# A change to a kernel

A Trainium2 kernel in Tile for eight cores. Each change is traced through the code before it is run; then its result is given, and at the end why.

## The inputs

From the reference program:

~~~python
kernel_name = 'mk_conv_seq_d1_conv_nchw256_150d15'
_drawn_inputs = setup_float32
def setup_float32(seed: int = 0):
    np.random.seed(seed)
    _w = jnp.asarray
    def _rec_inputs():
        import jax
        import jax.numpy as jnp
        _gk = jax.random.key(0)
        x = -7.109e-05 + 0.9999 * jax.random.normal(jax.random.fold_in(_gk, 1), (4, 256, 256, 256), jnp.float32)
        return x
    x = _rec_inputs()
    def _L0_conv_setup():
        import jax, jax.numpy as jnp
        from jax import lax
        import numpy as np
        K = 3
        def _hamming2d():
            return jnp.asarray(np.outer(np.hamming(K), np.hamming(K)), dtype=jnp.float32)
        key = jax.random.key(0)
        k1, k2, k3 = jax.random.split(key, 3)
        B, C, H, W = (4, 256, 256, 256)
        comp = 64
        x = jax.random.normal(k1, (B, C, H, W), dtype=jnp.float32)
        w_comp = jax.random.normal(k2, (comp, C), dtype=jnp.float32) * np.sqrt(2.0 / (C + comp))
        w_gen = jax.random.normal(k3, (K * K, comp, 3, 3), dtype=jnp.float32) * 0.001
        b_gen = jnp.zeros((K * K,), dtype=jnp.float32)
        return {'x': x, 'w_comp': w_comp, 'w_gen': w_gen, 'b_gen': b_gen}
    _L0_conv_all = _L0_conv_setup()
    _L0_conv_in = {k: v for k, v in _L0_conv_all.items() if k in ('w_comp', 'w_gen', 'b_gen', )}
    del _L0_conv_all
    return {
        "x": x,
        "L0_conv_w_comp": _L0_conv_in["w_comp"],
        "L0_conv_w_gen": _L0_conv_in["w_gen"],
        "L0_conv_b_gen": _L0_conv_in["b_gen"],
    }
def setup_float32(seed=0):
    import zlib
    import numpy as np
    out = dict(_drawn_inputs(seed))
    spreads = {'L0_conv_b_gen': (0.0, 0.8)}
    factors = {'L0_conv_w_comp': 8.0, 'L0_conv_w_gen': 8.0}
    for name, (base, spread) in spreads.items():
        noise = np.random.default_rng([zlib.crc32(name.encode()), seed]).standard_normal(out[name].shape)
        drawn = base * np.exp(spread * noise) if base else spread * noise
        out[name] = jnp.asarray(drawn.astype(out[name].dtype))
    for name, factor in factors.items():
        out[name] = (out[name] * factor).astype(out[name].dtype)
    return out
def setup_inputs():
    return {k: jnp.asarray(v).astype(jnp.bfloat16) for k, v in setup_float32(0).items()}
~~~

## The kernel

This version passes the check below.

~~~python
import numpy as np
import ml_dtypes
import concourse.bass as bass
from concourse import mybir
from concourse.libnrt import (
    PhysicalAddress,
    get_dma_mask_from_physical,
    logical_to_physical_core_id,
)
BF = mybir.dt.bfloat16
F32 = mybir.dt.float32
ALU = mybir.AluOpType
ACTF = mybir.ActivationFunctionType
POOL = mybir.EngineType.Pool
H = W = 256
NB = 4
NW = 7
NS = 2
TR, TC = 4, 16
HR, HC = TR + 2, TC + 2
NPX = HR * HC
NT = W // TC
HI = [57 * i % 256 for i in range(9)]
KI = [(9 * h) // 256 for h in HI]
STRIPS = 9 * NB
LROWS = 44
PLANE = LROWS * W
ZW = W + 2
ZU = 69
def input_shard_spec():
    return {}
def _tables():
    zt = np.zeros((128, 8, ZU + 128), np.float32)
    for c in range(8):
        for k in range(9):
            zt[c * 9 + k, c, ZU + (k // 3) * HC + k % 3] = -1.0
    pick = np.zeros((128, 3, 9), np.float32)
    for ky in range(3):
        for kx in range(3):
            for k in range(9):
                p = (ky * 3 + kx) * 9 + k
                pick[p, kx, k] = 1.0
    win = np.hamming(3)
    ham = np.tile(np.outer(win, win).astype(np.float32).reshape(1, 9), (128, 1))
    wrap = np.ones((8, 128, 2), np.float32)
    wrap[1, :, 0] = 0.0
    wrap[7, :, 1] = 0.0
    return zt, pick, ham, wrap
def _low8(mask):
    out = n = 0
    for i in range(16):
        if mask >> i & 1 and n < 8:
            out |= 1 << i
            n += 1
    return out
def _root(arm):
    phys = logical_to_physical_core_id(
        arm.logical - arm.logical % 8, arm.node_id_4, trn_type="TRN2"
    )
    return (
        PhysicalAddress.from_phys(phys, node_id=arm.node_id_4),
        get_dma_mask_from_physical(int(arm) % 128, phys),
    )
def _merge(*jobs):
    live = [[g, 0, n] for g, n in jobs]
    while live:
        job = min(live, key=lambda j: (j[1] + 0.5) / j[2])
        try:
            next(job[0])
            job[1] += 1
        except StopIteration:
            live.remove(job)
        yield
def _chain(*gens):
    for g in gens:
        yield from g
def _run(g):
    for _ in g:
        pass
def kernel(tc, ins, outs):
    nc = tc.nc
    x, out = ins["x"], outs[0]
    wcomp, wgen, bgen = ins["L0_conv_w_comp"], ins["L0_conv_w_gen"], ins["L0_conv_b_gen"]
    zt_np, pick_np, ham_np, wrap_np = _tables()
    eye_np = np.eye(128, dtype=np.float32)
    cat = np.concatenate(
        [eye_np, pick_np.reshape(128, 27), zt_np.reshape(128, -1)], axis=1
    )
    t_cat = nc.inline_tensor(cat.astype(ml_dtypes.bfloat16), name="tcat")
    t_ham = nc.inline_tensor(ham_np, name="tham")
    t_wrap = nc.inline_tensor(wrap_np, name="twrap")
    pid = nc.partition_id()
    xr = x.rearrange("b (h p) r w -> b p h (r w)", h=2)
    orr = out.rearrange("b (h p) r w -> b p h (r w)", h=2)
    planes = [tc.dram_tile([10 * PLANE], BF, name=f"planes{b}") for b in range(NB)]
    with (
        tc.sbuf_pool(name="const", bufs=1) as cp,
        tc.sbuf_pool(name="xin", bufs=3) as xp,
        tc.sbuf_pool(name="work", bufs=2) as wp,
        tc.sbuf_pool(name="xts", bufs=4) as xtp,
        tc.sbuf_pool(name="stage", bufs=3) as sp,
        tc.sbuf_pool(name="tmp", bufs=2) as tp,
        tc.psum_pool(name="pa", bufs=3) as pap,
        tc.psum_pool(name="po", bufs=2) as pop,
        tc.psum_pool(name="p1", bufs=1) as p1,
    ):
        wc = cp.tile([64, 256], BF, name="wc")
        nc.scalar.dma_start(out=wc[:], in_=wcomp[:, :])
        wg = cp.tile([64, 9, 9], BF, name="wg")
        nc.scalar.dma_start(out=wg[:], in_=wgen.rearrange("k o y x -> o k (y x)"))
        consts = cp.tile([128, cat.shape[1]], BF, name="consts")
        n0 = 128 + 27
        nc.scalar.dma_start(out=consts[:, 0:n0], in_=t_cat[:, 0:n0])
        wrapm = cp.tile([128, 2], F32, name="wrapm")
        nc.scalar.dma_start(
            out=wrapm[:],
            in_=t_wrap[bass.ds(pid, 1)].rearrange("o p s -> (o p) s"),
        )
        bias = cp.tile([128, 9], BF, name="bias")
        nc.scalar.dma_start(
            out=bias[:], in_=bgen.rearrange("(o k) -> o k", o=1).to_broadcast([128, 9])
        )
        hamt = cp.tile([128, 9], F32, name="hamt")
        nc.scalar.dma_start(out=hamt[:], in_=t_ham[:, :])
        nc.scalar.dma_start(out=consts[:, n0:], in_=t_cat[:, n0:])
        ident = consts[:, 0:128]
        pick = consts[:, 128:n0].rearrange("p (a k) -> p a k", a=3)
        seltab = consts[:, n0:].rearrange("p (c u) -> p c u", c=8)
        xsb = [cp.tile([128, 2 * HR * W + 2], BF, name=f"xs{i}") for i in range(3)]
        kab = [cp.tile([128, TC, 9], BF, name=f"ka{i}") for i in range(2)]
        xt = [cp.tile([128, 2, NT * NPX + 32], BF, name=f"xt{i}") for i in range(2)]
        zsh = [cp.tile([128, 8 * ZW + 2], BF, name=f"zsh{i}") for i in range(2)]
        zs = cp.tile([128, 48, ZW], BF, name="zs")
        wz = cp.tile([128, 2, 128], BF, name="wz")
        nc.vector.memset(wz[:, :, 81:128], 0.0)
        nc.vector.memset(zs[:, :, W:], 0.0)
        for t in zsh:
            nc.vector.memset(t[:, 0:2], 0.0)
        for t in xt:
            nc.vector.memset(t[:, :, NT * NPX :], 0.0)
        for t in xsb:
            nc.vector.memset(t[:, 0:1], 0.0)
            nc.vector.memset(t[:, 2 * HR * W + 1 :], 0.0)
        for h in range(2):
            pw = p1.tile([128, 81], F32, name="ps")
            nc.tensor.matmul(
                pw[:],
                wc[:, h * 128 : (h + 1) * 128],
                wg[:].rearrange("o k t -> o t k"),
                start=True,
                stop=True,
            )
            nc.vector.tensor_copy(wz[:, h, 0:81], pw[:])
        ring = cp.tile([128, NW, NS, 2048], BF, name="ring")
        count = {"c": 0, "s": 0, "z": 0}
        def evac(flag, dst, src):
            if flag:
                nc.scalar.copy(dst, src)
            else:
                nc.vector.tensor_copy(dst, src)
        def zrows(xtile, n, idx):
            for r0 in range(0, n, 2):
                m = min(2, n - r0)
                pz = pap.tile([128, 2, W], F32, name="pa")
                for h in range(2):
                    nc.tensor.matmul(
                        pz[:, 0:m, :],
                        wz[:, h, :],
                        xtile[:, h, r0 * W : (r0 + m) * W],
                        start=h == 0,
                        stop=h == 1,
                    )
                count["z"] += 1
                evac(True, zs[0:81, idx + r0 : idx + r0 + m, 0:W], pz[0:81, 0:m, :])
                yield
        def shift(eng, idx, n):
            t = zsh[count["c"] % 2]
            count["c"] += 1
            for ky in range(3):
                eng.dma_start(
                    out=t[27 * ky : 27 * ky + 27, 2 : 2 + n * ZW],
                    in_=zs[27 * ky : 27 * ky + 27, idx + ky : idx + ky + n, :].rearrange(
                        "p r w -> p (r w)"
                    ),
                )
            return t
        def softmax(eng, t, n, dst):
            ng = 2 * n
            shp = [128, ng, 9]
            pl = p1.tile(shp, F32, name="pl")
            nc.tensor.matmul(
                pl[:], ident, bias[:].unsqueeze(1).to_broadcast(shp), start=True, stop=False,
                skip_group_check=True,
            )
            for g in range(ng):
                f0 = 1 + (g // 2) * ZW + (g % 2) * 128
                for kx in range(3):
                    nc.tensor.matmul(
                        pl[:, g, :],
                        t[0:81, f0 + kx : f0 + kx + 128],
                        pick[0:81, kx, :],
                        start=False,
                        stop=(g == ng - 1 and kx == 2),
                        skip_group_check=True,
                    )
                if g % 4 == 3:
                    yield
            mx = tp.tile([128, ng], F32, name="mx")
            nc.vector.tensor_reduce(mx[:], pl[:], mybir.AxisListType.X, ALU.max)
            e = tp.tile(shp, F32, name="e")
            nc.vector.tensor_tensor(
                e[:], pl[:], mx[:].unsqueeze(2).to_broadcast(shp), ALU.subtract
            )
            yield
            nc.scalar.activation(e[:], e[:], ACTF.Exp)
            yield
            s1 = tp.tile([128, ng], F32, name="s1")
            nc.vector.tensor_reduce(s1[:], e[:], mybir.AxisListType.X, ALU.add)
            nc.vector.reciprocal(s1[:], s1[:])
            sm = tp.tile([128, n // 4, 9, 8], BF, name="sm")
            nc.vector.tensor_tensor(
                sm[:].rearrange("p a k g -> p a g k"),
                e[:].rearrange("p (a g) k -> p a g k", g=8),
                s1[:]
                .rearrange("p (a g) -> p a g", g=8)
                .unsqueeze(3)
                .to_broadcast([128, n // 4, 8, 9]),
                ALU.mult,
            )
            yield
            pt = p1.tile([72, n // 4, 128], F32, name="ps")
            for a in range(n // 4):
                nc.tensor.matmul(
                    pt[:, a, :],
                    sm[:, a].rearrange("p k g -> p (k g)"),
                    ident,
                    start=True,
                    stop=True,
                )
            st = tp.tile([72, n // 4, 128], BF, name="st")
            nc.scalar.copy(st[:], pt[:])
            for a in range(n // 4):
                eng.dma_start(out=dst(a), in_=st[:, a, :])
            yield
        def plane_ap(b, slot, row):
            d = planes[b]
            return bass.AP(
                tensor=d.tensor,
                offset=d.offset + slot * PLANE + row * W,
                ap=[[PLANE, 9], [128, 8], [1, 128]],
            )
        def tiles(xs, s, res):
            xtile = xt[s]
            base = xs[:, 0:1]
            pitch = NT * NPX + 32
            for h in range(2):
                nc.vector.tensor_copy(
                    xtile[:, h, 0 : NT * NPX].rearrange("p (t r c) -> p t r c", t=NT, r=HR),
                    bass.AP(
                        tensor=base.tensor,
                        offset=base.offset + h * HR * W,
                        ap=[list(base.ap[0]), [TC, NT], [W, HR], [1, HC]],
                    ),
                )
            nc.vector.tensor_copy(
                bass.AP(
                    tensor=xtile[:].tensor,
                    offset=xtile[:].offset,
                    ap=[
                        list(xtile[:].ap[0]),
                        [pitch, 2],
                        [HC, HR],
                        [(NT - 1) * NPX + HC - 1, 2],
                    ],
                ),
                bass.AP(
                    tensor=base.tensor,
                    offset=base.offset + 2,
                    ap=[list(base.ap[0]), [HR * W, 2], [W, HR], [W - 3, 2]],
                ),
            )
            xT = xtp.tile([128, NT, 256], BF, name="xT")
            res.append(xT)
            yield
            for g in range(NT // 2):
                pa = pap.tile([128, 2, 256], F32, name="pa")
                for i in range(2):
                    t = 2 * g + i
                    for h in range(2):
                        nc.tensor.matmul(
                            pa[:, i, h * 128 : (h + 1) * 128],
                            xtile[:, h, t * NPX : t * NPX + 128],
                            ident,
                            start=True,
                            stop=True,
                        )
                evac(g % 4 != 3, xT[0:NPX, 2 * g : 2 * g + 2, :], pa[0:NPX])
                yield
        def weights(ka, res):
            shp = [128, TC, 9]
            kr = tp.tile(shp, F32, name="kr")
            nc.vector.tensor_tensor(
                kr[:], ka[:], hamt[:].unsqueeze(1).to_broadcast(shp), ALU.mult
            )
            s2 = tp.tile([128, TC], F32, name="s2")
            nc.vector.tensor_reduce(s2[:], kr[:], mybir.AxisListType.X, ALU.add)
            nc.vector.tensor_scalar(s2[:], s2[:], 1e-8, None, ALU.add)
            yield
            nc.vector.reciprocal(s2[:], s2[:])
            kn = tp.tile(shp, BF, name="kn")
            nc.vector.tensor_tensor(
                kn[:], kr[:], s2[:].unsqueeze(2).to_broadcast(shp), ALU.mult
            )
            nc.vector.tensor_scalar(kn[:, :, 4], kn[:, :, 4], 2.0, None, ALU.subtract)
            yield
            pt = p1.tile([72, 2, 128], F32, name="ps")
            for a in range(2):
                nc.tensor.matmul(
                    pt[:, a, :],
                    kn[:, 8 * a : 8 * a + 8, :].rearrange("p c k -> p (c k)"),
                    ident,
                    start=True,
                    stop=True,
                )
            kt = tp.tile([72, 2, 128], BF, name="kt")
            nc.vector.tensor_copy(kt[:], pt[:])
            res.append(kt)
            yield
        def combine(xts, kts, emit):
            kt = kts[0]
            kb = wp.tile([128, 2, NT, 64], BF, name="kb")
            for r in range(TR):
                pk = p1.tile([128, TC, 2, NT], F32, name="pk")
                for c in range(TC):
                    off = ZU - (r * HC + c)
                    nc.tensor.matmul(
                        pk[:, c],
                        seltab[0:72, c % 8, off : off + 128],
                        kt[:, c // 8, :].rearrange("p (s r t) -> p s r t", s=2, r=TR)[
                            :, :, r, :
                        ],
                        start=True,
                        stop=True,
                    )
                evac(
                    r % 2,
                    kb[0:NPX, :, :, r * TC : (r + 1) * TC].rearrange("p s t c -> p c s t"),
                    pk[0:NPX],
                )
                yield
            for s in range(2):
                o = sp.tile([128, 2, TR, W], BF, name="o")
                for h in range(2):
                    for g in range(2):
                        po = pop.tile([128, 8, 64], F32, name="po")
                        for i in range(8):
                            t = 8 * g + i
                            nc.tensor.matmul(
                                po[:, i, :],
                                xts[s][0:NPX, t, h * 128 : (h + 1) * 128],
                                kb[0:NPX, s, t, :],
                                start=True,
                                stop=True,
                            )
                        dst = o[:, h, :, g * 128 : (g + 1) * 128].rearrange(
                            "p r (t c) -> p t r c", t=8
                        )
                        evac(h == 0 and g == 0, dst, po[:].rearrange("p t (r c) -> p t r c", r=TR))
                        yield
                emit(s, o)
        with tc.collective(
            replica_groups=[list(range(8))],
            shared_outs=[ring[:]],
            sems=(NW + 1) * NS,
        ) as c:
            recv = [[c.sems[w * NS + s] for s in range(NS)] for w in range(NW)]
            cred = c.sems[NW * NS :]
            c.wait_entry_barrier(synchronizes=[ring[:]])
            with tc.If(pid == 0) as cmp:
                for t in kab:
                    nc.gpsimd.memset(t[:], 0.0)
                nc.gpsimd.memset(zs[:, 5:7, :], 0.0)
                def part1(b):
                    eng = nc.sync
                    xa = xp.tile([128, 2, 8 * W], BF, name="x1")
                    eng.dma_start(out=xa[:, :, 0 : 5 * W], in_=xr[b, :, :, 251 * W : 256 * W])
                    xb = xp.tile([128, 2, 8 * W], BF, name="x1")
                    eng.dma_start(out=xb[:], in_=xr[b, :, :, 0 : 8 * W])
                    xc = xp.tile([128, 2, 8 * W], BF, name="x1")
                    eng.dma_start(out=xc[:, :, 0:W], in_=xr[b, :, :, 8 * W : 9 * W])
                    yield from zrows(xa, 5, 0)
                    yield from zrows(xb, 8, 7)
                    yield from zrows(xc, 1, 15)
                    eng = nc.scalar
                    t0 = shift(eng, 0, 4)
                    t1 = shift(eng, 6, 8)
                    yield from softmax(eng, t0, 4, lambda a: plane_ap(b, 1, 0))
                    yield from softmax(eng, t1, 8, lambda a: plane_ap(b, 0, 4 + 4 * a))
                def where(j, s, u):
                    n = 4 * j + 2 * s + u
                    return n // 4, n % 4, 28 + 57 * (n % 4)
                def prep(j, xts, kts):
                    eng = nc.gpsimd
                    ka = kab[j % 2]
                    for s in range(2):
                        xs = xsb[count["s"] % 3]
                        count["s"] += 1
                        for u in range(2):
                            b, i, h0 = where(j, s, u)
                            eng.dma_start(
                                out=xs[:, 1 : 1 + 2 * HR * W].rearrange(
                                    "p (h f) -> p h f", h=2
                                )[:, :, 3 * u * W : (3 * u + 3) * W],
                                in_=xr[b, :, :, (h0 - 1) * W : (h0 + 2) * W],
                            )
                            lo = (2 * i + 1) * PLANE + i * W
                            q = 64 * s + 3 * NT * u
                            eng.dma_start(
                                out=ka[q : q + NT].rearrange("p c k -> p (c k)"),
                                in_=planes[b][lo : lo + 9 * W].rearrange("(p f) -> p f", p=NT),
                            )
                        yield from tiles(xs, s, xts)
                    yield from weights(ka, kts)
                def own(j):
                    xts, kts = [], []
                    yield from prep(j, xts, kts)
                    def emit(s, o):
                        for u in range(2):
                            b, i, h0 = where(j, s, u)
                            nc.gpsimd.dma_start(
                                out=orr[b, :, :, h0 * W : (h0 + 1) * W], in_=o[:, :, 3 * u, :]
                            )
                    yield from combine(xts, kts, emit)
                def rounds():
                    for k in range(STRIPS):
                        for w in range(NW):
                            b, h0 = k // 9, 4 * w + HI[k % 9]
                            slot = ring[:, w, k % NS]
                            c.wait_inc(recv[w][k % NS], 8, acquire=[slot])
                            nc.sync.dma_start(
                                out=orr[b, :, :, h0 * W : (h0 + TR) * W],
                                in_=slot.rearrange("p (h f) -> p h f", h=2),
                            )
                        if k + NS < STRIPS:
                            c.remote_sem_update_broadcast(
                                cred[k % NS], release=[ring[:, :, k % NS]]
                            )
                            c.wait_inc(cred[k % NS], 2, block_collective=True)
                        yield
                with tc.manual_schedule(engines={mybir.EngineType.SP, POOL}):
                    _run(part1(0))
                    _run(_merge((own(0), 32), (part1(1), 24)))
                    _run(_merge((own(1), 32), (part1(2), 24)))
                    _run(_merge((own(2), 32), (part1(3), 24)))
                    _run(_merge((own(3), 32), (rounds(), 160)))
            with cmp.Else():
                eng = nc.sync
                m = eng.snap((pid + 6) % 7)
                r36 = eng.snap(m * 36)
                x1 = {}
                calc = {}
                def get(name):
                    if name not in calc:
                        if name == "last":
                            nx = eng.snap((m + 1) % 7)
                            v = eng.snap(nx * 36 + 4 * ((nx + 6) // 7))
                        elif name == "prev":
                            v = eng.snap((m * 36 + 255) % 256)
                        elif name == "wrapo":
                            v = nc.scalar.snap((1 - ((pid + 6) % 7) // 6) * PLANE)
                        elif name == "top":
                            v = eng.snap((m * 4 + 2 * ((6 - m) // 6) + 255) % 256)
                        else:
                            v = eng.snap((m * 4 + (HI[4] + 4) - 2 * (m // 6)) % 256)
                        calc[name] = v
                    return calc[name]
                def load1(b, u):
                    if u > 6 or (b, u) in x1:
                        return
                    xa = xp.tile([128, 2, 8 * W], BF, name="x1")
                    row, n = (
                        (get("prev"), 1)
                        if u == 0
                        else (get("last"), 5) if u == 6 else (r36 + 8 * (u - 1), 8)
                    )
                    eng.dma_start(
                        out=xa[:, :, 0 : n * W], in_=xr[b, :, :, bass.ds(row * W, n * W)]
                    )
                    x1[b, u] = (xa, n)
                def zunit(b, u):
                    xa, n = x1[b, u]
                    yield from zrows(xa, n, 0 if u == 0 else 43 if u == 6 else 8 * u - 7)
                    if u == 0:
                        nc.vector.tensor_scalar(
                            zs[0:81, 0, 0:W], zs[0:81, 0, 0:W], wrapm[0:81, 0:1], None, ALU.mult
                        )
                    if u == 6:
                        for d, f in ((41, 43), (42, 40)):
                            nc.vector.tensor_scalar(
                                zs[0:81, d, 0:W],
                                zs[0:81, f, 0:W],
                                wrapm[0:81, 1:2],
                                None,
                                ALU.mult,
                            )
                def write(b, ch):
                    if ch < 5:
                        return lambda a: plane_ap(b, 1, 8 * ch + 4 * a)
                    def dst(a):
                        d = planes[b][bass.ds(get("wrapo") + 40 * W, 8 * PLANE + 4 * W)]
                        return bass.AP(
                            tensor=d.tensor,
                            offset=d.offset,
                            ap=[[PLANE, 9], [128, 8], [1, 128]],
                        )
                    return dst
                shifted = {}
                def piece(b, v):
                    load1(b, v + 2)
                    jobs = []
                    if v <= 6:
                        jobs.append((zunit(b, v), 4))
                    if v >= 3:
                        ch = v - 3
                        n = 8 if ch < 5 else 4
                        jobs.append((softmax(nc.scalar, shifted.pop(ch), n, write(b, ch)), n // 2 + 4))
                    yield from _merge(*jobs)
                    if 2 <= v <= 7:
                        shifted[v - 2] = shift(nc.scalar, *((8 * (v - 2), 8) if v < 7 else (42, 4)))
                def pieces(lst):
                    for b, v in lst:
                        if v == 0:
                            load1(b, 0)
                            load1(b, 1)
                        yield from piece(b, v)
                def loadx(p):
                    xss = []
                    for s in range(2):
                        k = 2 * p + s
                        b, i = k // 9, k % 9
                        xs = xsb[count["s"] % 3]
                        count["s"] += 1
                        xv = xs[:, 1 : 1 + 2 * HR * W].rearrange("p (h f) -> p h f", h=2)
                        lo = 1 if i == 0 else 0
                        hi = 5 if i == 4 else 6
                        eng.dma_start(
                            out=xv[:, :, lo * W : hi * W],
                            in_=xr[
                                b,
                                :,
                                :,
                                bass.ds(m * (4 * W) + (HI[i] - 1 + lo) * W, (hi - lo) * W),
                            ],
                        )
                        if i == 0:
                            eng.dma_start(
                                out=xv[:, :, 0:W], in_=xr[b, :, :, bass.ds(get("top") * W, W)]
                            )
                        if i == 4:
                            eng.dma_start(
                                out=xv[:, :, 5 * W :],
                                in_=xr[b, :, :, bass.ds(get("bot") * W, W)],
                            )
                        xss.append(xs)
                    return xss
                def loadk(p):
                    ka = kab[p % 2]
                    for s in range(2):
                        k = 2 * p + s
                        b, i = k // 9, k % 9
                        o0 = (KI[i] + 1) * PLANE + i * W
                        eng.dma_start(
                            out=ka[64 * s : 64 * s + 64].rearrange("p c k -> p (c k)"),
                            in_=planes[b][o0 : o0 + 36 * W].rearrange("(p f) -> p f", p=64),
                        )
                    return ka
                def emitter(p):
                    def emit(s, o):
                        k = 2 * p + s
                        if k >= NS:
                            c.wait_inc(cred[k % NS], 2, block_collective=True)
                        for arm in tc.SwitchCoreId([POOL], n=128):
                            r = arm.logical % 8
                            if r:
                                pa, mask = _root(arm)
                                c.remote_dma(
                                    ring[:, r - 1, k % NS],
                                    o[:].rearrange("p h r w -> p (h r w)"),
                                    remote_sem=recv[r - 1][k % NS],
                                    pid=pa.pnc,
                                    routing_id=pa.rid,
                                    dma_engine_mask=_low8(mask),
                                )
                    return emit
                with tc.manual_schedule(engines={mybir.EngineType.SP}):
                    load1(0, 1)
                    load1(0, 0)
                    load1(0, 2)
                    xss = {}
                    def first(xts):
                        xss[0] = loadx(0)
                        for s in range(2):
                            yield from tiles(xss[0][s], s, xts)
                    st = {0: ([], [])}
                    _run(_merge((pieces([(0, v) for v in range(6)]), 44)))
                    _run(
                        _merge((pieces([(0, v) for v in range(6, 9)]), 22), (first(st[0][0]), 18))
                    )
                    _run(weights(loadk(0), st[0][1]))
                    xss[1] = loadx(1)
                    slots = {}
                    for b, (lo, hi) in ((1, (0, 3)), (2, (3, 8)), (3, (8, 12))):
                        for v in range(9):
                            slots.setdefault(lo + v * (hi - lo) // 9, []).append((b, v))
                    def prep(p, xs, xts, kts):
                        ka = loadk(p)
                        yield from _merge(
                            (_chain(tiles(xs[0], 0, xts), tiles(xs[1], 1, xts)), 18),
                            (weights(ka, kts), 6),
                        )
                    for p in range(18):
                        jobs = [(combine(st[p][0], st[p][1], emitter(p)), 12)]
                        if p < 17:
                            st[p + 1] = ([], [])
                            jobs.append((prep(p + 1, xss.pop(p + 1), *st[p + 1]), 21))
                        lst = slots.get(p, [])
                        if lst:
                            jobs.append((pieces(lst), 10 * len(lst)))
                        _run(_merge(*jobs))
                        if p + 2 < 18:
                            xss[p + 2] = loadx(p + 2)
                        del st[p]
~~~

## The check

Each version is built for the chip and then run in the instruction-level simulator with its race detector on. The run must end, and the outputs must be finite and agree with the reference within bounds. A version can fail by a data race, a semaphore race, a deadlock, NaN or inf, wrong values, a read of memory that it has not written, or a refusal by the build. The simulator fills memory that was never written with NaN and refuses most reads of bytes that still belong to an earlier tile. Tile gives a tile its slot at its first write; tiles of one tag take their slots in the order in which the code first writes them, while other ready work may be reordered; a deadlock over slots is found when the kernel is built. The race detector takes semaphore waits and drains, with what follows from them, as order. Queue order serves between TensorE's matmuls and transposes, except in the row-tile case below; on another engine it does not order a compute instruction's write after an earlier compute instruction's read, whatever the distance. It also counts as data races, when nothing orders them, two engines on one PSUM bank and 32-partition quadrant, reads included; two matmuls from different row tiles of one tiling mode into one bank and quadrant; and two Pool instructions in which different Q7 cores both read or both write the same 16 partitions, the cores being counted from each operand's start partition. A wait on an engine's compute instruction covers its earlier compute instructions. Most reads of SBUF or PSUM bytes last written under another tensor's name are refused, padding included.

## Change 1, to the kernel above

~~~diff
--- before.py
+++ after.py
@@ -16,6 +16,8 @@
 NB = 4
 NW = 7
 NS = 2
+NC = NS + 1
+LAST = (3, 6)
 TR, TC = 4, 16
 HR, HC = TR + 2, TC + 2
 NPX = HR * HC
@@ -38,7 +40,7 @@
     for ky in range(3):
         for kx in range(3):
             for k in range(9):
-                p = (ky * 3 + kx) * 9 + k
+                p = ky * 32 + kx * 9 + k
                 pick[p, kx, k] = 1.0
     win = np.hamming(3)
     ham = np.tile(np.outer(win, win).astype(np.float32).reshape(1, 9), (128, 1))
@@ -95,10 +97,9 @@
     planes = [tc.dram_tile([10 * PLANE], BF, name=f"planes{b}") for b in range(NB)]
     with (
         tc.sbuf_pool(name="const", bufs=1) as cp,
-        tc.sbuf_pool(name="xin", bufs=3) as xp,
         tc.sbuf_pool(name="work", bufs=2) as wp,
         tc.sbuf_pool(name="xts", bufs=4) as xtp,
-        tc.sbuf_pool(name="stage", bufs=3) as sp,
+        tc.sbuf_pool(name="stage", bufs=5) as sp,
         tc.sbuf_pool(name="tmp", bufs=2) as tp,
         tc.psum_pool(name="pa", bufs=3) as pap,
         tc.psum_pool(name="po", bufs=2) as pop,
@@ -127,15 +128,15 @@
         pick = consts[:, 128:n0].rearrange("p (a k) -> p a k", a=3)
         seltab = consts[:, n0:].rearrange("p (c u) -> p c u", c=8)
         xsb = [cp.tile([128, 2 * HR * W + 2], BF, name=f"xs{i}") for i in range(3)]
+        x1b = [cp.tile([128, 2, 8 * W], BF, name=f"x1{i}") for i in range(3)]
         kab = [cp.tile([128, TC, 9], BF, name=f"ka{i}") for i in range(2)]
         xt = [cp.tile([128, 2, NT * NPX + 32], BF, name=f"xt{i}") for i in range(2)]
-        zsh = [cp.tile([128, 8 * ZW + 2], BF, name=f"zsh{i}") for i in range(2)]
-        zs = cp.tile([128, 48, ZW], BF, name="zs")
+        zb = cp.tile([128, 46 * ZW + 2], BF, name="zb")
+        zrow = zb[:, 2:].rearrange("p (r w) -> p r w", w=ZW)
         wz = cp.tile([128, 2, 128], BF, name="wz")
-        nc.vector.memset(wz[:, :, 81:128], 0.0)
-        nc.vector.memset(zs[:, :, W:], 0.0)
-        for t in zsh:
-            nc.vector.memset(t[:, 0:2], 0.0)
+        nc.vector.memset(wz[:], 0.0)
+        nc.vector.memset(zrow[:, :, W:], 0.0)
+        nc.vector.memset(zb[:, 0:2], 0.0)
         for t in xt:
             nc.vector.memset(t[:, :, NT * NPX :], 0.0)
         for t in xsb:
@@ -150,7 +151,10 @@
                 start=True,
                 stop=True,
             )
-            nc.vector.tensor_copy(wz[:, h, 0:81], pw[:])
+            nc.vector.tensor_copy(
+                wz[:, h, 0:96].rearrange("p (y j) -> p y j", y=3)[:, :, 0:27],
+                pw[:].rearrange("p (y j) -> p y j", y=3),
+            )
         ring = cp.tile([128, NW, NS, 2048], BF, name="ring")
         count = {"c": 0, "s": 0, "z": 0}
         def evac(flag, dst, src):
@@ -158,7 +162,17 @@
                 nc.scalar.copy(dst, src)
             else:
                 nc.vector.tensor_copy(dst, src)
-        def zrows(xtile, n, idx):
+        def put(pz, i, n, d, row, mask=None):
+            p = slice(32 * d, 32 * d + (27 if d == 2 else 32))
+            dst, src = zrow[p, row : row + n, 0:W], pz[p, i : i + n, :]
+            if mask is not None:
+                if count["z"] % 5 < 3:
+                    nc.scalar.activation(dst, src, ACTF.Copy, scale=wrapm[p, mask : mask + 1])
+                else:
+                    nc.vector.tensor_scalar(dst, src, wrapm[p, mask : mask + 1], None, ALU.mult)
+                return
+            evac(count["z"] % 5 < 3, dst, src)
+        def zrows(xtile, n, first, spans):
             for r0 in range(0, n, 2):
                 m = min(2, n - r0)
                 pz = pap.tile([128, 2, W], F32, name="pa")
@@ -171,20 +185,24 @@
                         stop=h == 1,
                     )
                 count["z"] += 1
-                evac(True, zs[0:81, idx + r0 : idx + r0 + m, 0:W], pz[0:81, 0:m, :])
+                for rlo, rhi, tlo, thi, base, mask in spans:
+                    for d in range(3):
+                        rows = [
+                            r
+                            for r in range(first + r0, first + r0 + m)
+                            if rlo <= r <= rhi and tlo <= r + 1 - d <= thi
+                        ]
+                        if rows:
+                            put(
+                                pz,
+                                rows[0] - first - r0,
+                                len(rows),
+                                d,
+                                base + rows[0] + 1 - d,
+                                mask,
+                            )
                 yield
-        def shift(eng, idx, n):
-            t = zsh[count["c"] % 2]
-            count["c"] += 1
-            for ky in range(3):
-                eng.dma_start(
-                    out=t[27 * ky : 27 * ky + 27, 2 : 2 + n * ZW],
-                    in_=zs[27 * ky : 27 * ky + 27, idx + ky : idx + ky + n, :].rearrange(
-                        "p r w -> p (r w)"
-                    ),
-                )
-            return t
-        def softmax(eng, t, n, dst):
+        def softmax(eng, row, n, dst, res):
             ng = 2 * n
             shp = [128, ng, 9]
             pl = p1.tile(shp, F32, name="pl")
@@ -193,12 +211,12 @@
                 skip_group_check=True,
             )
             for g in range(ng):
-                f0 = 1 + (g // 2) * ZW + (g % 2) * 128
+                f0 = 1 + (row + g // 2) * ZW + (g % 2) * 128
                 for kx in range(3):
                     nc.tensor.matmul(
                         pl[:, g, :],
-                        t[0:81, f0 + kx : f0 + kx + 128],
-                        pick[0:81, kx, :],
+                        zb[0:91, f0 + kx : f0 + kx + 128],
+                        pick[0:91, kx, :],
                         start=False,
                         stop=(g == ng - 1 and kx == 2),
                         skip_group_check=True,
@@ -228,6 +246,8 @@
                 ALU.mult,
             )
             yield
+            res.append((eng, sm, n, dst))
+        def spread(eng, sm, n, dst):
             pt = p1.tile([72, n // 4, 128], F32, name="ps")
             for a in range(n // 4):
                 nc.tensor.matmul(
@@ -368,34 +388,44 @@
                         evac(h == 0 and g == 0, dst, po[:].rearrange("p t (r c) -> p t r c", r=TR))
                         yield
                 emit(s, o)
+        m = nc.sync.snap((pid + 6) % 7)
+        r36 = nc.sync.snap(m * 36)
+        rprev = nc.sync.snap((m * 36 + 255) % 256)
+        x1 = {}
+        for u, row, n in ((1, r36, 8), (0, rprev, 1), (2, r36 + 8, 8)):
+            xa = x1b[u]
+            nc.sync.dma_start(
+                out=xa[:, :, 0 : n * W], in_=xr[0, :, :, bass.ds(row * W, n * W)]
+            )
+            x1[0, u] = (xa, n)
         with tc.collective(
             replica_groups=[list(range(8))],
             shared_outs=[ring[:]],
-            sems=(NW + 1) * NS,
+            sems=NW * NS + 2 * NC,
         ) as c:
             recv = [[c.sems[w * NS + s] for s in range(NS)] for w in range(NW)]
-            cred = c.sems[NW * NS :]
+            cred = [c.sems[NW * NS + a * NC : NW * NS + (a + 1) * NC] for a in range(2)]
             c.wait_entry_barrier(synchronizes=[ring[:]])
             with tc.If(pid == 0) as cmp:
                 for t in kab:
                     nc.gpsimd.memset(t[:], 0.0)
-                nc.gpsimd.memset(zs[:, 5:7, :], 0.0)
+                nc.gpsimd.memset(zrow[:, 3:7, :], 0.0)
                 def part1(b):
-                    eng = nc.sync
-                    xa = xp.tile([128, 2, 8 * W], BF, name="x1")
+                    eng = nc.gpsimd
+                    xa = x1b[0]
                     eng.dma_start(out=xa[:, :, 0 : 5 * W], in_=xr[b, :, :, 251 * W : 256 * W])
-                    xb = xp.tile([128, 2, 8 * W], BF, name="x1")
+                    xb = x1b[1]
                     eng.dma_start(out=xb[:], in_=xr[b, :, :, 0 : 8 * W])
-                    xc = xp.tile([128, 2, 8 * W], BF, name="x1")
+                    xc = x1b[2]
                     eng.dma_start(out=xc[:, :, 0:W], in_=xr[b, :, :, 8 * W : 9 * W])
-                    yield from zrows(xa, 5, 0)
-                    yield from zrows(xb, 8, 7)
-                    yield from zrows(xc, 1, 15)
-                    eng = nc.scalar
-                    t0 = shift(eng, 0, 4)
-                    t1 = shift(eng, 6, 8)
-                    yield from softmax(eng, t0, 4, lambda a: plane_ap(b, 1, 0))
-                    yield from softmax(eng, t1, 8, lambda a: plane_ap(b, 0, 4 + 4 * a))
+                    yield from zrows(xa, 5, 251, [(251, 255, 252, 255, -252, None)])
+                    yield from zrows(xb, 8, 0, [(0, 8, 0, 7, 6, None)])
+                    yield from zrows(xc, 1, 8, [(0, 8, 0, 7, 6, None)])
+                    res = []
+                    yield from softmax(eng, 0, 4, lambda a: plane_ap(b, 1, 0), res)
+                    yield from spread(*res.pop())
+                    yield from softmax(eng, 6, 8, lambda a: plane_ap(b, 0, 4 + 4 * a), res)
+                    yield from spread(*res.pop())
                 def where(j, s, u):
                     n = 4 * j + 2 * s + u
                     return n // 4, n % 4, 28 + 57 * (n % 4)
@@ -441,33 +471,34 @@
                                 out=orr[b, :, :, h0 * W : (h0 + TR) * W],
                                 in_=slot.rearrange("p (h f) -> p h f", h=2),
                             )
-                        if k + NS < STRIPS:
-                            c.remote_sem_update_broadcast(
-                                cred[k % NS], release=[ring[:, :, k % NS]]
-                            )
-                            c.wait_inc(cred[k % NS], 2, block_collective=True)
+                            if k + NS < STRIPS and w in LAST:
+                                a = LAST.index(w)
+                                lo = 0 if a == 0 else LAST[0] + 1
+                                c.remote_sem_update_broadcast(
+                                    cred[a][k % NC], release=[ring[:, lo : w + 1, k % NS]]
+                                )
+                                c.wait_inc(cred[a][k % NC], 2, block_collective=True)
                         yield
-                with tc.manual_schedule(engines={mybir.EngineType.SP, POOL}):
+                with tc.manual_schedule():
+                    ring_rounds = rounds()
                     _run(part1(0))
-                    _run(_merge((own(0), 32), (part1(1), 24)))
-                    _run(_merge((own(1), 32), (part1(2), 24)))
-                    _run(_merge((own(2), 32), (part1(3), 24)))
-                    _run(_merge((own(3), 32), (rounds(), 160)))
+                    _run(_merge((own(0), 40), (part1(1), 24)))
+                    rest = _chain(
+                        _merge((own(1), 40), (part1(2), 24)),
+                        _merge((own(2), 40), (part1(3), 24)),
+                        own(3),
+                    )
+                    _run(_merge((rest, 170), (ring_rounds, 20)))
             with cmp.Else():
                 eng = nc.sync
-                m = eng.snap((pid + 6) % 7)
-                r36 = eng.snap(m * 36)
-                x1 = {}
                 calc = {}
                 def get(name):
                     if name not in calc:
                         if name == "last":
                             nx = eng.snap((m + 1) % 7)
                             v = eng.snap(nx * 36 + 4 * ((nx + 6) // 7))
-                        elif name == "prev":
-                            v = eng.snap((m * 36 + 255) % 256)
                         elif name == "wrapo":
-                            v = nc.scalar.snap((1 - ((pid + 6) % 7) // 6) * PLANE)
+                            v = (1 - ((pid + 6) % 7) // 6) * PLANE
                         elif name == "top":
                             v = eng.snap((m * 4 + 2 * ((6 - m) // 6) + 255) % 256)
                         else:
@@ -477,9 +508,9 @@
                 def load1(b, u):
                     if u > 6 or (b, u) in x1:
                         return
-                    xa = xp.tile([128, 2, 8 * W], BF, name="x1")
+                    xa = x1b[(7 * b + u) % 3]
                     row, n = (
-                        (get("prev"), 1)
+                        (rprev, 1)
                         if u == 0
                         else (get("last"), 5) if u == 6 else (r36 + 8 * (u - 1), 8)
                     )
@@ -489,20 +520,15 @@
                     x1[b, u] = (xa, n)
                 def zunit(b, u):
                     xa, n = x1[b, u]
-                    yield from zrows(xa, n, 0 if u == 0 else 43 if u == 6 else 8 * u - 7)
                     if u == 0:
-                        nc.vector.tensor_scalar(
-                            zs[0:81, 0, 0:W], zs[0:81, 0, 0:W], wrapm[0:81, 0:1], None, ALU.mult
-                        )
-                    if u == 6:
-                        for d, f in ((41, 43), (42, 40)):
-                            nc.vector.tensor_scalar(
-                                zs[0:81, d, 0:W],
-                                zs[0:81, f, 0:W],
-                                wrapm[0:81, 1:2],
-                                None,
-                                ALU.mult,
-                            )
+                        spans = [(-1, -1, 0, 39, 0, 0)]
+                    elif u == 5:
+                        spans = [(32, 39, 0, 39, 0, None), (39, 39, 40, 43, 2, 1)]
+                    elif u == 6:
+                        spans = [(40, 40, 0, 39, 0, 1), (40, 44, 40, 43, 2, None)]
+                    else:
+                        spans = [(0, 39, 0, 39, 0, None)]
+                    yield from zrows(xa, n, 8 * u - 8 if u else -1, spans)
                 def write(b, ch):
                     if ch < 5:
                         return lambda a: plane_ap(b, 1, 8 * ch + 4 * a)
@@ -514,24 +540,27 @@
                             ap=[[PLANE, 9], [128, 8], [1, 128]],
                         )
                     return dst
-                shifted = {}
+                pend = []
                 def piece(b, v):
-                    load1(b, v + 2)
                     jobs = []
+                    if pend:
+                        jobs.append((spread(*pend.pop()), 1))
                     if v <= 6:
                         jobs.append((zunit(b, v), 4))
-                    if v >= 3:
+                    if 3 <= v <= 8:
                         ch = v - 3
                         n = 8 if ch < 5 else 4
-                        jobs.append((softmax(nc.scalar, shifted.pop(ch), n, write(b, ch)), n // 2 + 4))
+                        row = 8 * ch if ch < 5 else 42
+                        e2 = nc.gpsimd if b == 0 else eng
+                        jobs.append((softmax(e2, row, n, write(b, ch), pend), n // 2 + 3))
                     yield from _merge(*jobs)
-                    if 2 <= v <= 7:
-                        shifted[v - 2] = shift(nc.scalar, *((8 * (v - 2), 8) if v < 7 else (42, 4)))
+                    load1(b, v + 3)
                 def pieces(lst):
                     for b, v in lst:
                         if v == 0:
+                            load1(b, 1)
                             load1(b, 0)
-                            load1(b, 1)
+                            load1(b, 2)
                         yield from piece(b, v)
                 def loadx(p):
                     xss = []
@@ -577,41 +606,49 @@
                 def emitter(p):
                     def emit(s, o):
                         k = 2 * p + s
-                        if k >= NS:
-                            c.wait_inc(cred[k % NS], 2, block_collective=True)
-                        for arm in tc.SwitchCoreId([POOL], n=128):
-                            r = arm.logical % 8
-                            if r:
-                                pa, mask = _root(arm)
-                                c.remote_dma(
-                                    ring[:, r - 1, k % NS],
-                                    o[:].rearrange("p h r w -> p (h r w)"),
-                                    remote_sem=recv[r - 1][k % NS],
-                                    pid=pa.pnc,
-                                    routing_id=pa.rid,
-                                    dma_engine_mask=_low8(mask),
-                                )
+                        for a in range(2):
+                            if k >= NS:
+                                c.wait_inc(cred[a][(k - NS) % NC], 2, block_collective=True)
+                            for arm in tc.SwitchCoreId([POOL], n=128):
+                                r = arm.logical % 8
+                                if r and (r - 1 > LAST[0]) == bool(a):
+                                    pa, mask = _root(arm)
+                                    c.remote_dma(
+                                        ring[:, r - 1, k % NS],
+                                        o[:].rearrange("p h r w -> p (h r w)"),
+                                        remote_sem=recv[r - 1][k % NS],
+                                        pid=pa.pnc,
+                                        routing_id=pa.rid,
+                                        dma_engine_mask=_low8(mask),
+                                    )
                     return emit
-                with tc.manual_schedule(engines={mybir.EngineType.SP}):
-                    load1(0, 1)
-                    load1(0, 0)
-                    load1(0, 2)
+                with tc.manual_schedule(engines={mybir.EngineType.SP, POOL}):
                     xss = {}
                     def first(xts):
-                        xss[0] = loadx(0)
                         for s in range(2):
                             yield from tiles(xss[0][s], s, xts)
                     st = {0: ([], [])}
-                    _run(_merge((pieces([(0, v) for v in range(6)]), 44)))
+                    _run(pieces([(0, v) for v in range(6)]))
+                    xss[0] = loadx(0)
+                    _run(pieces([(0, v) for v in range(6, 8)]))
                     _run(
-                        _merge((pieces([(0, v) for v in range(6, 9)]), 22), (first(st[0][0]), 18))
-                    )
-                    _run(weights(loadk(0), st[0][1]))
+                        _merge(
+                            (tiles(xss[0][0], 0, st[0][0]), 9),
+                            (_chain(spread(*pend.pop())), 1),
+                        )
+                    )
+                    ka0 = loadk(0)
                     xss[1] = loadx(1)
-                    slots = {}
+                    _run(
+                        _merge(
+                            (tiles(xss[0][1], 1, st[0][0]), 9),
+                            (weights(ka0, st[0][1]), 6),
+                        )
+                    )
+                    slots = {0: [(0, 8), (0, 9)]}
                     for b, (lo, hi) in ((1, (0, 3)), (2, (3, 8)), (3, (8, 12))):
-                        for v in range(9):
-                            slots.setdefault(lo + v * (hi - lo) // 9, []).append((b, v))
+                        for v in range(10):
+                            slots.setdefault(lo + v * (hi - lo) // 10, []).append((b, v))
                     def prep(p, xs, xts, kts):
                         ka = loadk(p)
                         yield from _merge(
@@ -625,7 +662,9 @@
                             jobs.append((prep(p + 1, xss.pop(p + 1), *st[p + 1]), 21))
                         lst = slots.get(p, [])
                         if lst:
-                            jobs.append((pieces(lst), 10 * len(lst)))
+                            jobs.append((pieces(lst), 11 * len(lst)))
+                        if p == 0:
+                            _run(jobs.pop(0)[0])
                         _run(_merge(*jobs))
                         if p + 2 < 18:
                             xss[p + 2] = loadx(p + 2)
~~~

### Trace

1. Hunks in order.
 - Constants: `NC = 3`, `LAST = (3, 6)`. `pick` rows move to `ky * 32 + kx * 9 + k`.
 - Pool `xin` goes, tag `o` has 5 slots, and three const tiles `x1b` appear. `zs` and both `zsh` become one `zb` of 46 rows with the view `zrow`.
 - `wz` is zeroed whole, then filled as three 27-column groups at pitch 32.
 - `put` and a new `zrows` evacuate each PSUM tile by ky into already shifted rows. `shift` is removed.
 - `softmax` reads `zb[0:91]`. Its transpose and store half becomes `spread`.
 - `m`, `r36`, `rprev` and three loads move ahead of the collective.
 - `cred` becomes two groups of three semaphores.
 - Core 0: `part1` uses the Pool queue, `rounds` gives two credits per round and is merged with `own`, and `manual_schedule()` names no engines.
 - Cores 1-7: spans, `pend`, a ten-piece schedule, two `SwitchCoreId` blocks per strip, POOL also manual.

2. Space. `x1b` is 3 x 8192 bytes, the same as `xin`. `zs` + `zsh` was 24768 + 2 x 4132 = 33032; `zb` is (46 x 258 + 2) x 2 = 23740. Stage grows by 2 x 4096 = 8192. The net is a decrease of 1100 bytes. PSUM tags stay at 3 + 2 + 3 (`ps`, `pl`, `pk`) = 8 banks.

3. Do weights and `pick` agree? `pw` column is t*9+k with t = 3ky+kx, so ky owns 27 consecutive columns, placed at 32ky. The largest used `pick` row is 64+18+8 = 90, inside 0:91. Rows 27-31 and 59-63 have zero `pick`, but NaN times zero would be NaN. `put` writes 32 partitions for d = 0 and 1, and `wz` columns 27-31 and 59-63 are zero through `nc.vector.memset(wz[:], 0.0)`, so those rows hold zeros. For d = 2 it writes 64..90. Everything read is covered.

4. Column edges. `f0 = 1 + (row + g // 2) * ZW + ...`. With row 0, g 0, kx 0 the read starts at element 1, zeroed by `zb[:, 0:2]`. For a later row the left neighbour is column 257 of the row before, zeroed by `zrow[:, :, W:]`. With g odd and kx 2 the last element is 1+128+2+127 = 258, which is column 256 of the same row, zero. Row 45 stays inside the tile.

5. Row spans on cores 1-7. Target is r+1-d, so ky = d reads source t-1+d, as the convolution wants.
 - u=0: r=-1, only d=0, row 0, mask column 0.
 - u=1: r 0..7 gives targets up to 8.
 - u=5: r=39 gives t=39 (d=1) and 38 (d=2); t=40 (d=0) goes masked to row 42.
 - u=6: r=40, d=2 gives t=39 masked; r 40..44 gives t 40..43 on rows 42..45 unmasked.
 The removed code masked `(41, 43)` and `(42, 40)`, which are the same two neighbours. Rows 40 and 41 get no data, and only their zero column 257 is read. Chunk ch, at v = ch+3, needs source 8ch+8 from unit ch+2; the last piece of that unit is v = ch+2. Chunk 4 needs unit 6, run at v=6; chunk 5 at v=8 is later still.

6. Core 0 rows. Span base -252 puts t 252..255 on rows 0..3; row 3 d=2 would need source 256 and is never written by `put`. `nc.gpsimd.memset(zrow[:, 3:7, :], 0.0)` covers it. Base 6 puts t 0..7 on rows 6..13; row 6 d=0 needs source -1, also in that memset. No later batch writes either spot, so the zeros last for b=1..3.

7. Operand legality. `put` starts at partitions 0, 32 and 64 on both sides, reads one PSUM input on ACT or DVE, and writes bf16 to SBUF. The masked form uses `scale=wrapm[p, ...]`, a float32 `[P,1]` operand; ScalarE activation tables in the Trainium skill allow per-partition scale pointers and PSUM operands for any function. z is 33 at the first masked put of cores 1-7 (33 % 5 = 3, DVE) and 57 for b=1 (ACT), so both paths are built. All spans of one `pz` use one engine.

8. `x1b` reuse without a pool. Buffer is `(7 * b + u) % 3`; `load1(b, v + 3)` follows piece v, which read that very buffer. For b=1, u=1 takes buffer 2, last used by (0,5), read long before. Tile derives waits from accesses, so the DMA waits for TensorE. On core 0 the early loads (m=6, rows 215 and 216..231, in bounds) are overwritten by `part1`, a tracked write after write.

9. Is every plane row stored before it is loaded, given the delay through `pend`? b=0: v=4 spreads chunk 0, v=7 spreads chunk 3, and the explicit `spread(*pend.pop())` stores chunk 4 before `ka0 = loadk(0)`, which reads rows 0..36. `loadk(1)` reads up to row 38. `loadk(2)` reads i=5 to row 40, traced at p=1; chunk 5 is stored by (0,9) at p=0. b=1: k=9 is loaded at p=3, while v=9 falls at 9*3//10 = 2. b=2 ends at p=7, loaded at p=8; b=3 ends at p=11, loaded at p=12. At p=0, pieces (0,8) find `pend` empty, which is handled.

10. Slots. `xs` ring: `loadx(1)` takes xs2 and xs0, after the first `tiles` has read xs0. `ps` is written and evacuated without a yield between. At most one `sm` is pending while one is made, against two slots. Only one `softmax` is live at a time, so `pl` with one slot closes. Trace order therefore frees each slot before it is needed, and forced engine order on core 0 adds no cycle.

11. Credits, the riskiest. Root at round k, after w=3, increments `cred[0][k % 3]`; after w=6, `cred[1][k % 3]`. A sender at strip k waits for `(k - NS) % NC`: k=2 index 0, k=35 index 0 from root round 33, the last one with k+2 < 36. Counts match at 34 each.
 Can root's increment k meet a wait still owed for k-3? For cred[1]: root has received strip k from all seven. A group-0 core sent strip k after `emit` of k-1, which waited on both groups for k-3. For cred[0]: root has strip k from w 0..3, and from round k-1 strip k-1 of w 4..6, each sent after waiting cred[0] for k-3. Three semaphores suffice in both; two would not. `block_collective=True` and manual POOL keep the waits in order.
 Group split: `r - 1 > 3` is w 4..6, equal to `release=[ring[:, lo : w + 1, ...]]` with lo 4. The reuse of a slot and of `recv[w][k % 2]` at k+2 follows the credit for that same w.

12. Liveness across cores. Root's rounds now sit between `own` and `part1` work on Pool; a receive wait may stall core 0's own loads, but no sender needs core 0's own strips. Senders need credits, and credits need received strips, the SP output copies and the work queued ahead of them on core 0's Pool. For the sender, the Pool stores of b=0 end in p=0, before the first credit wait at k=2. No cycle shows.

13. Remaining: `wrapo` is now a bare `pid` expression, used by gpsimd and sync; its largest end is PLANE + 40W + 8 PLANE + 4W = 10 PLANE, in bounds. How the builder lowers it per engine, and what `manual_schedule()` without engines covers, is not printed.

14. Nothing followed led to a failure. The riskiest new access is the early per-group credit; it is closed by `c.wait_inc(cred[a][(k - NS) % NC], 2, block_collective=True)` with three semaphores per group. Residual doubt lies in unseen builder handling. The forecast is a pass.

Verdict before the run: it passes the check (chance of passing: 77 in 100).

### Result

The version passed the check.

## Why change 1 passed

A near version failed with a semaphore race:

~~~text
concourse.bass_interp.WorkerRaceCondition: Worker process crashed during simulation: 2 (exit code 1), 3 (exit code 1), 4 (exit code 1), 5 (exit code 1), 6 (exit code 1), 7 (exit code 1), 8 (exit code 1)
Worker 2 raised bass_rust.SemaphoreRace: core 0 (I-963) increments semaphore 117:collective_16_88 from 2 to 4 and is ordered neither after Pool (I-27304)'s wait for it >= 2 nor after core 0 (I-826) (incremented it to 2), which that wait counted: on hardware it may land first and be what that wait saw instead.
(The other workers' errors are in this exception's `raised`, and on stderr.)
~~~

From that version to this one:

~~~diff
--- before.py
+++ after.py
@@ -17,4 +17,5 @@
 NW = 7
 NS = 2
+NC = NS + 1
 LAST = (3, 6)
 TR, TC = 4, 16
@@ -401,8 +402,8 @@
             replica_groups=[list(range(8))],
             shared_outs=[ring[:]],
-            sems=(NW + 2) * NS,
+            sems=NW * NS + 2 * NC,
         ) as c:
             recv = [[c.sems[w * NS + s] for s in range(NS)] for w in range(NW)]
-            cred = [c.sems[(NW + a) * NS : (NW + a + 1) * NS] for a in range(2)]
+            cred = [c.sems[NW * NS + a * NC : NW * NS + (a + 1) * NC] for a in range(2)]
             c.wait_entry_barrier(synchronizes=[ring[:]])
             with tc.If(pid == 0) as cmp:
@@ -475,7 +476,7 @@
                                 lo = 0 if a == 0 else LAST[0] + 1
                                 c.remote_sem_update_broadcast(
-                                    cred[a][k % NS], release=[ring[:, lo : w + 1, k % NS]]
+                                    cred[a][k % NC], release=[ring[:, lo : w + 1, k % NS]]
                                 )
-                                c.wait_inc(cred[a][k % NS], 2, block_collective=True)
+                                c.wait_inc(cred[a][k % NC], 2, block_collective=True)
                         yield
                 with tc.manual_schedule():
@@ -608,5 +609,5 @@
                         for a in range(2):
                             if k >= NS:
-                                c.wait_inc(cred[a][k % NS], 2, block_collective=True)
+                                c.wait_inc(cred[a][(k - NS) % NC], 2, block_collective=True)
                             for arm in tc.SwitchCoreId([POOL], n=128):
                                 r = arm.logical % 8
~~~

The place most exposed is the reuse of credit semaphores once the credits are split in two groups. The rule comes from the message: an increment must be ordered after the earlier wait on that semaphore, or after the increment which that wait counted, since it could otherwise be what the wait saw.

`emit` waits for `cred[0]`, sends if the core is w 0..3, then waits for `cred[1]` and sends if it is w 4..6. With two semaphores per group, root's round 2 raises index 0 again, from 2 to 4. For `cred[1]` it has received strip 2, but a w 0..3 core sends strip 2 before its own `cred[1]` wait. For `cred[0]` it needs strip 2 only from w 0..3, so a w 4..6 core may not yet have waited. The message shows Pool's wait for >= 2 and core 0's two increments, to 2 and then to 4, which are the first two on one index: rounds 0 and 2, or rounds 1 and 3, where the same argument holds.

`NC = NS + 1` with `cred[a][k % NC]` and `cred[a][(k - NS) % NC]` delays reuse to round 3. Root's `cred[1]` there follows strip 3 of every sender, and its `cred[0]` follows strip 3 of w 0..3 and, through root's own blocking wait on round 2's `cred[1]`, strip 2 of w 4..6. All were sent after the strip-2 waits on both groups. `block_collective=True` makes these Pool waits that hold the core's later sends and signals.

On a chip. No chip run of this version is shown, and a pass in the simulator leaves that open.

The trace in hindsight. The forecast was right. Step 11 decided it: it derives that three semaphores suffice and "two would not", which the near version's message bears out.

Step 10 is false: "`loadx(1)` takes xs2 and xs0, after the first `tiles` has read xs0". Core 0's four `prep` calls leave `count["s"]` at 8, so `loadx(0)` takes xs2 and xs0, and `loadx(1)` takes xs1 and xs2; the first `tiles` reads xs2. The order still closes.

Step 5 is false in "only their zero column 257 is read": that holds for row 41; row 40 is not read, since chunk 4 ends at row 39, column 256, and chunk 5 starts at row 41, column 257.

Step 13 rested on unprinted lowering of `wrapo` and of `manual_schedule()`; the pass settles both for this build.

To carry over. When one credit per round is split into groups whose members send between the waits, work out for every member and group which wait, or which increments counted by that wait, each later increment on the same semaphore follows; reuse may need one more semaphore than there are slots.
